# Routed-expert weight and bias prefetch on the sync queue: loads gated on a change of expert

A Trainium2 kernel in raw Bass, reviewed for correctness before it was run.

## The reference

~~~python
import numpy as np
import jax
import jax.numpy as jnp
def _softmax(x, axis=-1):
    return jax.nn.softmax(x, axis=axis)
def _gelu(x):
    return jax.nn.gelu(x, approximate=True)
def _silu(x):
    return jax.nn.silu(x)
def _sigmoid(x):
    return jax.nn.sigmoid(x)
def _layernorm(x, axis=-1, eps=1e-05):
    m = jnp.mean(x, axis=axis, keepdims=True)
    v = jnp.var(x, axis=axis, keepdims=True)
    return (x - m) / jnp.sqrt(v + eps)
def _scatter_add(tgt, idx, src, axis=0):
    return tgt.at[idx].add(src)
def _segment_sum(src, seg, n):
    return jax.ops.segment_sum(src, seg, n)
kernel_name = 'mk_prb_d1_jaxref_r4_463ead'
def setup_inputs(seed: int=0):
    np.random.seed(seed)
    _w = jnp.asarray
    def _L0_attn_setup():
        import jax, jax.numpy as jnp
        import numpy as np
        B, S, D, DV = (1, 1024, 256, 256)
        key = jax.random.key(seed)
        kq, kk, kv, ks, kp = jax.random.split(key, 5)
        return {'q': jax.random.normal(kq, (B, S, D), dtype=jnp.float32), 'k': jax.random.normal(kk, (B, S, D), dtype=jnp.float32), 'v': jax.random.normal(kv, (B, S, DV), dtype=jnp.float32), 'scale_factor': jax.random.normal(ks, (1,), dtype=jnp.float32), 'dropout_p': jax.random.uniform(kp, (1,), dtype=jnp.float32)}
    _L0_attn_in = _L0_attn_setup()
    def _L0_ffn_setup():
        import jax, jax.numpy as jnp
        import numpy as np
        import math
        N_EMBD = 256
        HIDDEN = 4 * N_EMBD
        N_EXPERTS = 8
        TOP_K = 2
        B, T = (4, 512)
        def new_gelu(x):
            c = math.sqrt(2.0 / math.pi)
            return 0.5 * x * (1.0 + jnp.tanh(c * (x + 0.044715 * x * x * x)))
        def _moe_forward(x, Wfc_s, bfc_s, Wproj_s, bproj_s, Wr, Wfc, bfc, Wproj, bproj):
            Bb, Tt, C = x.shape
            xf = x.reshape(Bb * Tt, C)
            N = Bb * Tt
            shared = new_gelu(xf @ Wfc_s + bfc_s) @ Wproj_s + bproj_s
            logits = xf @ Wr
            probs = jax.nn.softmax(logits, axis=-1)
            topk_p, topk_i = jax.lax.top_k(probs, TOP_K)
            topk_p = topk_p / jnp.sum(topk_p, axis=-1, keepdims=True)
            gate = jnp.zeros((N, N_EXPERTS), dtype=xf.dtype)
            gate = gate.at[jnp.arange(N)[:, None], topk_i].add(topk_p)
            routed = jnp.zeros_like(xf)
            for e in range(N_EXPERTS):
                h = new_gelu(xf @ Wfc[e] + bfc[e]) @ Wproj[e] + bproj[e]
                routed = routed + h * gate[:, e:e + 1]
            return (shared + routed).reshape(Bb, Tt, C)
        key = jax.random.key(seed)
        ks = jax.random.split(key, 10)
        s = 0.02
        return {'x': jax.random.normal(ks[0], (B, T, N_EMBD), dtype=jnp.float32), 'Wfc_s': jax.random.normal(ks[1], (N_EMBD, HIDDEN), dtype=jnp.float32) * s, 'bfc_s': jnp.zeros((HIDDEN,), dtype=jnp.float32), 'Wproj_s': jax.random.normal(ks[2], (HIDDEN, N_EMBD), dtype=jnp.float32) * s, 'bproj_s': jnp.zeros((N_EMBD,), dtype=jnp.float32), 'Wr': jax.random.normal(ks[3], (N_EMBD, N_EXPERTS), dtype=jnp.float32) * s, 'Wfc': jax.random.normal(ks[4], (N_EXPERTS, N_EMBD, HIDDEN), dtype=jnp.float32) * s, 'bfc': jnp.zeros((N_EXPERTS, HIDDEN), dtype=jnp.float32), 'Wproj': jax.random.normal(ks[5], (N_EXPERTS, HIDDEN, N_EMBD), dtype=jnp.float32) * s, 'bproj': jnp.zeros((N_EXPERTS, N_EMBD), dtype=jnp.float32)}
    _L0_ffn_in = _L0_ffn_setup()
    _d = {'L0_attn_q': _L0_attn_in['q'], 'L0_attn_k': _L0_attn_in['k'], 'L0_attn_v': _L0_attn_in['v'], 'L0_attn_scale_factor': _L0_attn_in['scale_factor'], 'L0_attn_dropout_p': _L0_attn_in['dropout_p'], 'L0_ffn_Wfc_s': _L0_ffn_in['Wfc_s'], 'L0_ffn_bfc_s': _L0_ffn_in['bfc_s'], 'L0_ffn_Wproj_s': _L0_ffn_in['Wproj_s'], 'L0_ffn_bproj_s': _L0_ffn_in['bproj_s'], 'L0_ffn_Wr': _L0_ffn_in['Wr'], 'L0_ffn_Wfc': _L0_ffn_in['Wfc'], 'L0_ffn_bfc': _L0_ffn_in['bfc'], 'L0_ffn_Wproj': _L0_ffn_in['Wproj'], 'L0_ffn_bproj': _L0_ffn_in['bproj']}
    _x0 = _d['L0_attn_q']
    _d['L0_attn_q'] = jax.random.normal(jax.random.fold_in(jax.random.key(seed), 1), (8, 512, 256), dtype=_x0.dtype)
    del _x0
    return _d
def reference(L0_attn_q, L0_attn_k, L0_attn_v, L0_attn_scale_factor, L0_attn_dropout_p, L0_ffn_Wfc_s, L0_ffn_bfc_s, L0_ffn_Wproj_s, L0_ffn_bproj_s, L0_ffn_Wr, L0_ffn_Wfc, L0_ffn_bfc, L0_ffn_Wproj, L0_ffn_bproj):
    def _L0_attn_ref(q, k, v, scale_factor, dropout_p):
        import jax, jax.numpy as jnp
        import numpy as np
        B, S, D, DV = (1, 1024, 256, 256)
        b, s, d = q.shape
        step = s // 4
        scale = q[:, ::step].reshape(b, -1)
        qk = jnp.einsum('bsd,btd->bst', q, k)
        scaled_qk = qk * scale[:, None, :]
        softmax_qk = jax.nn.softmax(scaled_qk, axis=-1)
        return jnp.einsum('bst,btv->bsv', softmax_qk, v)
    def _L0_ffn_ref(x, Wfc_s, bfc_s, Wproj_s, bproj_s, Wr, Wfc, bfc, Wproj, bproj):
        import jax, jax.numpy as jnp
        import numpy as np
        import math
        N_EMBD = 256
        HIDDEN = 4 * N_EMBD
        N_EXPERTS = 8
        TOP_K = 2
        B, T = (4, 512)
        def new_gelu(x):
            c = math.sqrt(2.0 / math.pi)
            return 0.5 * x * (1.0 + jnp.tanh(c * (x + 0.044715 * x * x * x)))
        def _moe_forward(x, Wfc_s, bfc_s, Wproj_s, bproj_s, Wr, Wfc, bfc, Wproj, bproj):
            Bb, Tt, C = x.shape
            xf = x.reshape(Bb * Tt, C)
            N = Bb * Tt
            shared = new_gelu(xf @ Wfc_s + bfc_s) @ Wproj_s + bproj_s
            logits = xf @ Wr
            probs = jax.nn.softmax(logits, axis=-1)
            topk_p, topk_i = jax.lax.top_k(probs, TOP_K)
            topk_p = topk_p / jnp.sum(topk_p, axis=-1, keepdims=True)
            gate = jnp.zeros((N, N_EXPERTS), dtype=xf.dtype)
            gate = gate.at[jnp.arange(N)[:, None], topk_i].add(topk_p)
            routed = jnp.zeros_like(xf)
            for e in range(N_EXPERTS):
                h = new_gelu(xf @ Wfc[e] + bfc[e]) @ Wproj[e] + bproj[e]
                routed = routed + h * gate[:, e:e + 1]
            return (shared + routed).reshape(Bb, Tt, C)
        return _moe_forward(x, Wfc_s, bfc_s, Wproj_s, bproj_s, Wr, Wfc, bfc, Wproj, bproj)
    x = L0_attn_q
    xn = _layernorm(x, axis=-1)
    x = x + _L0_attn_ref(xn, L0_attn_k, L0_attn_v, L0_attn_scale_factor, L0_attn_dropout_p) + _L0_ffn_ref(xn, L0_ffn_Wfc_s, L0_ffn_bfc_s, L0_ffn_Wproj_s, L0_ffn_bproj_s, L0_ffn_Wr, L0_ffn_Wfc, L0_ffn_bfc, L0_ffn_Wproj, L0_ffn_bproj)
    return x
_drawn_inputs = setup_inputs
def setup_inputs(seed=0):
    import zlib
    import numpy as np
    out = dict(_drawn_inputs(seed))
    spreads = {'L0_ffn_bfc_s': (0.0, 0.305),
     'L0_ffn_bproj_s': (0.0, 0.1),
     'L0_ffn_bfc': (0.0, 0.444),
     'L0_ffn_bproj': (0.0, 0.1)}
    factors = {}
    for name, (base, spread) in spreads.items():
        noise = np.random.default_rng([zlib.crc32(name.encode()), seed]).standard_normal(out[name].shape)
        drawn = base * np.exp(spread * noise) if base else spread * noise
        out[name] = jnp.asarray(drawn.astype(out[name].dtype))
    for name, factor in factors.items():
        out[name] = (out[name] * factor).astype(out[name].dtype)
    return out
~~~

## The kernel before

This version passed the check below.

Parts that the change does not touch are left out, as marked.

~~~python
from contextlib import ExitStack, contextmanager
import concourse.bass as bass
from concourse import mybir
TOKENS, D = 4096, 256
BATCH, QLEN, KEYS = 8, 512, 1024
HID, EXPERTS, TOP = 1024, 8, 2
P = 128
TILE = 256
SUB = TILE // P
DC = D // P
HC = HID // P
BANKS = 4
SHARED = TOKENS // TILE
UNIT = 64
UNIT_SHIFT = 6
UNITS = (TOKENS * TOP + EXPERTS * (UNIT - 1)) // UNIT
HALVES, QUARTERS = EXPERTS, EXPERTS - 1
FULLS = (UNITS - 2 * HALVES - QUARTERS) // 4
SMALL = HALVES + QUARTERS
ROUTED = FULLS + SMALL
Q0, MIXED = 2 * HALVES, 2 * SMALL
KINDS = ((0, 0, FULLS, TILE), (1, FULLS, FULLS + HALVES, P), (2, FULLS + HALVES, ROUTED, UNIT))
CAP = TOKENS + P
SPARE = EXPERTS * CAP
QT = TOKENS // P
KC = KEYS // P
KH = KC // 2
WS = 256.0
EPS = 1e-5
ROW = 2 * D
ROWX = ROW + 4
QUADS = 4
QW = ROW // QUADS
NA = 8
R0 = NA
S3 = NA + ROUTED
GATHERS = 4
WARM = 31
X_LOADS = ((0, 1), (1, 1), (2, 2), (4, 4), (8, 4), (12, 4))
def size_of(j):
    if j % 2 == 0 or j >= MIXED:
        return TILE
    return P if j < Q0 else UNIT
def moe_attention_block(nc, q, k, v, wfc_s, bfc_s, wproj_s, bproj_s, wr, wfc, bfc, wproj, bproj, out):
    f32, f16 = mybir.dt.float32, mybir.dt.float16
    i32, u32 = mybir.dt.int32, mybir.dt.uint32
    ALU = mybir.AluOpType
    ACT = mybir.ActivationFunctionType
    AX = mybir.AxisListType.X
    ds = bass.ds
    x_rows = q.rearrange("b s d -> (b s) d")
    out_rows = out.rearrange("b s d -> (b s) d")
# ... lines 53 to 58 left out
    def dram(name, shape, dt):
        return nc.dram_tensor(name, shape, dt, kind="Internal").ap()
    slots_x = dram("slots_x", (SPARE + TILE, ROWX), f16)
    tokens_y = dram("tokens_y", (TOP * TOKENS + TOP, D), f32)
    bias_e = dram("bias_e", (EXPERTS, D + 1), f32)
    key_scale = dram("key_scale", (SHARED, SUB * D), f32)
    wpack = dram("wpack", (EXPERTS * P, 4 * 2048), f16)
    k_pass = dram("k_pass", (KEYS, ROW), f16)
    bfct_d = dram("bfct_d", (P, EXPERTS * HC), f32)
    ctx = ExitStack()
    with ctx:
        def sb(name, shape, dt):
            return ctx.enter_context(nc.sbuf_tensor(name, shape, dt))
        def sem(name):
            return ctx.enter_context(nc.semaphore(name))
        def sem2(name):
            return [sem(name + "_even"), sem(name + "_odd")]
        def sb2(name, shape, dt):
            return [sb(name + str(n), shape, dt) for n in range(2)]
        ident_h = sb("ident_h", [P, P], f16)
        ident_f = sb("ident_f", [P, P], f32)
# ... lines 80 to 115 left out
        w_shared = sb2("w_shared", [P, 4096], f16)
        b_rows = sb("b_rows", [EXPERTS * HC + HC, P], f32)
        b_t = sb("b_t", [P, EXPERTS * HC + HC], f32)
        b_fc = sb2("b_fc", [P, HC], f32)
        b_pj = sb2("b_pj", [P, D + 1], f32)
        tail = sb2("tail", [P, SUB, 2], f32)
        to_i = sb2("to_i", [P, SUB], i32)
        b_pj_s = b_pj[0][0:EXPERTS, 0:D]
        b_both = sb("b_both", [EXPERTS, D + 1], f32)
        h32 = sb("h32", [P, HC, TILE], f32)
        h_split = sb2("h_split", [P, 2, HC, TILE], f16)
        cnt = sb("cnt", [P, EXPERTS], f32)
        cnt_i = sb("cnt_i", [P, EXPERTS], i32)
# ... lines 129 to 147 left out
        step_r = sb("step_r", [1, ROUTED], f32)
        tab_e = sb("tab_e", [1, ROUTED], i32)
        tab_x = sb("tab_x", [1, ROUTED], i32)
        tab_pad = sb("tab_pad", [1, EXPERTS], i32)
# ... lines 152 to 166 left out
        k_quad = [t[:, :].bitcast(f16).rearrange("p (t n) -> p t n", n=QW) for t in prob]
        w_fc = w_split
        w_pj = [t[:, :].bitcast(f16) for t in w_stage]
        k_split = [t[:, :, :, :].rearrange("p h c n -> p (h c n)").rearrange("p (c n) -> p c n", c=KH) for t in p_t]
        stages = [t[:, :] for t in w_stage] + [y_rows[:, :, :, :].rearrange("p g k d -> p (g k d)"),
# ... lines 172 to 174 left out
        ps_h = ctx.enter_context(nc.psum_tensor("ps_h", [P, BANKS * 512], f32))
        ps_v = ctx.enter_context(nc.psum_tensor("ps_v", [P, 1024], f32))
        ps_t = ctx.enter_context(nc.psum_tensor("ps_t", [P, 1024], f32))
# ... lines 178 to 182 left out
        def lg_ps(bank):
            return bank[:, 0:SUB * 2 * EXPERTS]
        def rk_ps(bank):
            return bank[:, 32:32 + SUB * EXPERTS]
        cn_ps = side[0][:, 48:48 + EXPERTS]
        bt_ps = misc[:, 128:128 + EXPERTS * HC + HC]
        s_const = sem("s_const")
        s_bias_in = sem("s_bias_in")
# ... lines 191 to 201 left out
        s_xs_in = sem2("s_xs_in")
        s_wfc_in = sem2("s_wfc_in")
        s_bfc_in = sem2("s_bfc_in")
        s_wpj_in = sem2("s_wpj_in")
        s_bpjx_in = sem2("s_bpjx_in")
        s_kv_in = sem2("s_kv_in")
        s_sc_in = sem2("s_sc_in")
# ... lines 209 to 236 left out
        s_row_tail = sem("s_row_tail")
        s_bias_e = sem("s_bias_e")
        s_wsc = sem("s_wsc")
        s_whi = sem("s_whi")
        s_wlo = sem("s_wlo")
        s_mm1 = sem("s_mm1")
        s_gelu = sem("s_gelu")
        s_hhi = sem("s_hhi")
        s_hlo = sem("s_hlo")
        s_mm2 = sem("s_mm2")
        s_ev = sem("s_ev")
        s_kv_hi = sem("s_kv_hi")
        s_kv_lo = sem("s_kv_lo")
# ... lines 250 to 267 left out
        LNA, RA, RB, TABLE = 5, 9, 6, 50
        CONSTS = 19
        COUNT_READ, PAD_ROWS = 5, 6
        def chain(eng, s, start):
# ... lines 272 to 274 left out
            def link(ins, wait=False):
                ins.then_inc(s, 1)
                at[0] = at[0] + 1
                if wait:
                    settle()
            return link, settle
        def wait_ge(eng, s, value):
            eng.wait_ge(s, value)
            eng.nop(nofuse=True)
        @contextmanager
        def pairs(eng, first, end):
            with eng.Fori(0, (end - first) // 2) as m:
                yield eng.snap(m * 2 + first)
        def nth(n, par, each=16):
            return (n - par) * (each // 2) + each
        def rows(ap, first, n):
            return ap[ds(first, n), :].rearrange("(a p) d -> p a d", p=P)
        JOBS = 2 * EXPERTS
        SLOW = 10
        def scale_slot(n):
            return 2 * n if n < SLOW else 2 * SLOW + (n - SLOW) + (n - SLOW) // 3
        def hi_slot(n):
            return 2 * n + 1 if n < SLOW else scale_slot(n)
        def lo_slot(n, half):
            return 2 * n + 2 + half if n < SLOW else scale_slot(n) + 2
        LATE = list(range(NA * SUB, QT)) + list(range(NA * SUB))
        SUMS = (range(0, 5), range(5, 10), range(10, 15), range(15, 20), range(20, 24), range(24, 28), range(28, 32), ())
        def scattered(j, par, mixed):
            if mixed:
                return j * 24 + par * 8
            return j * 32 - 16 * SMALL
        def x_half(i, hl):
            return x_split[i % 3][:, :, 0:ROW].rearrange("p a (f h c) -> p h a f c", h=2, c=DC)[:, hl]
        def k_half(h, hl):
            return k_split[h].rearrange("p k (f h c) -> p h k f c", h=2, c=DC)[:, hl]
        def k_rowwise(h):
            return prob[h][:, :].rearrange("p (k c f) -> p k f c", k=KH, c=DC)
        def by_chunk(t):
            return t[:, :, :].rearrange("p a (c f) -> p a f c", c=DC)
        HH = HID // 2
        def half_cols(w, h, at=0):
            return w[:, at:at + DC * HID].rearrange("p (c n) -> p c n", c=DC)[:, :, h * HH:(h + 1) * HH]
        block = ctx.enter_context(nc.Block())
        @block.sync
        def _(sp):
# ... lines 320 to 323 left out
            def load_job(n):
# ... lines 325 to 331 left out
                elif n == 3:
                    wait_ge(sp, s_hlo, BANKS * NA)
                else:
                    wait_ge(sp, s_wlo, 2 * (n - 2))
                if n < EXPERTS:
                    src = wfc_rows[n * D:(n + 1) * D, :].rearrange("(c p) n -> p c n", p=P)
                else:
                    src = wproj_rows[(n - EXPERTS) * HID:(n - EXPERTS + 1) * HID, :].rearrange("(c p) n -> p c n", p=P)
                sp.dma_start(stages[n % 4].rearrange("p (c n) -> p c n", c=DC if n < EXPERTS else HC), src
                             ).then_inc(s_w_in[n % 4], 16)
            def store_job(n):
                wait_ge(sp, s_wlo, 2 * (n + 2))
                if n < EXPERTS:
                    dst = wpack[n * P:(n + 1) * P, 0:4096]
                else:
                    dst = wpack[(n - EXPERTS) * P:(n - EXPERTS + 1) * P, 4096:8192]
                sp.dma_start(dst, splits[n % 4]).then_inc(s_w_out[n % 4], 16)
            def store_row(i):
                par = i % 2
# ... lines 351 to 353 left out
            def load_scale(b):
# ... lines 355 to 358 left out
                src = key_scale[2 * b:2 * b + 2, :].rearrange("r n -> (r n)")
                sp.dma_start(scale_b[b % 2][:, :], src.partition_broadcast(P)).then_inc(s_sc_in[b % 2], 16)
            load_x(0)
            for h in range(2):
                sp.dma_start(half_cols(w_stage[0], h),
                             wfc_s[:, h * HH:(h + 1) * HH].rearrange("(c p) n -> p c n", p=P)).then_inc(s_w0_in[h], 16)
            sp.dma_start(wr32[:, :, :], wr.rearrange("(c p) e -> p c e", p=P)).then_inc(s_wr_in, 16)
            sp.dma_start(b_rows[0:EXPERTS * HC, :], bfc_rows).then_inc(s_bias_in, 16)
            sp.dma_start(b_rows[EXPERTS * HC:, :], bfc_s_rows).then_inc(s_bias_in, 16)
            load_x(1)
            sp.dma_start(w_stage[1][:, :].rearrange("p (c n) -> p c n", c=HC),
                         wproj_s.rearrange("(c p) n -> p c n", p=P)).then_inc(s_wproj_in, 16)
            sp.dma_start(b_pj_s[:, :], bproj_s.partition_broadcast(EXPERTS)).then_inc(s_bpj_in, 16)
            sp.dma_start(b_both[:, 0:D], bproj).then_inc(s_bpj_in, 16)
            load_x(2)
            wait_ge(sp, s_const, CONSTS)
            for a in range(SUB):
                sp.dma_start(rows(slots_x, SPARE + a * P, P), zeros[:, :, :]).then_inc(s_pad, 16)
            store_row(0)
            for n in range(2):
                sp.dma_start(prob[n][:, :].rearrange("p (c n) -> p c n", c=KH), rows(k_rows, n * KH * P, KH * P)
                             ).then_inc(s_kv_in[0], 16)
            load_job(0)
            wait_ge(sp, s_bt, 1)
            sp.dma_start(bfct_d, b_t[:, 0:EXPERTS * HC]).then_inc(s_bt_out, 16)
            wait_ge(sp, s_bias, 1)
            sp.dma_start(bias_e, b_both[:, :]).then_inc(s_bias_e, 16)
            load_x(3)
            store_row(1)
            for i in range(1, NA):
                if i == 1:
                    load_scale(0)
                if i == 2:
                    sp.dma_start(v_stage, rows(v_rows, 0, KEYS)).then_inc(s_kv_in[1], 16)
                if i == 3:
                    load_x(4)
                if i == 4:
                    load_scale(1)
                if i == 5:
                    load_x(5)
                if i in (3, 4):
                    h = i - 3
                    wait_ge(sp, s_kv_lo, h + 1)
                    sp.dma_start(rows(k_pass, h * KH * P, KH * P), k_split[h]).then_inc(s_k_out[h], 16)
                if i in (4, 5):
                    h = i - 4
                    wait_ge(sp, s_k_out[h], 16)
                    for qd in range(QUADS):
                        src = k_pass[h * KH * P:(h + 1) * KH * P, qd * QW:(qd + 1) * QW].rearrange("(b t) f -> t b f", t=32)
                        sp.dma_start(k_quad[h][qd * 32:(qd + 1) * 32, :, :], src).then_inc(s_k_in[h], 16)
                store_row(i + 1)
                if i == 1:
                    load_job(1)
                if i == 6:
                    load_job(2)
            held = [sp.alloc_register(f"held{n}") for n in range(2)]
            other = [sp.alloc_register(f"other{n}") for n in range(2)]
            row_at = [sp.alloc_register(f"row_at{n}") for n in range(2)]
            def expert_of(j):
                return sp.value_load(tab_e[0:1, ds(j, 1)], min_val=0, max_val=EXPERTS - 1)
            def load_weights(j_par, e, dst, first_col, loaded, always):
                def load():
                    sp.dma_start(dst[:, :], wpack[ds(e * P, P), first_col:first_col + 4096]).then_inc(loaded, 16)
                if always:
                    load()
                else:
                    with sp.If(sp.snap(other[j_par]) != 0):
                        load()
                    with sp.Else():
                        sp.sem_inc(loaded, 16)
            def load_fc(j, par, first=False):
                if not first:
                    wait_ge(sp, s_mm1, BANKS * (R0 + j - 1))
                e = expert_of(j)
                if not first:
                    sp.reg_alu(other[par], held[par], e, ALU.subtract)
                sp.reg_mov(held[par], e)
                load_weights(par, e, w_fc[par], 0, s_wfc_in[par], first)
                if not first:
                    wait_ge(sp, s_gelu, BANKS * (R0 + j - 1))
                sp.dma_start(b_fc[par][:, :], bfct_d[:, ds(e * HC, HC)]).then_inc(s_bfc_in[par], 16)
            def load_pj(j, par, first=False):
                if not first:
                    wait_ge(sp, s_mm2, 2 * (R0 + j - 1))
                e = sp.snap(held[par], min_val=0, max_val=EXPERTS - 1)
                load_weights(par, e, w_pj[par], 4096, s_wpj_in[par], first)
                if not first:
                    wait_ge(sp, s_ev, 2 * (R0 + j - 1))
                if first:
                    wait_ge(sp, s_bias_e, 16)
                sp.dma_start(b_pj[par][:, :], bias_e[ds(e, 1), :].rearrange("e n -> (e n)").partition_broadcast(P)
                             ).then_inc(s_bpjx_in[par], 16)
            def load_slots(j, par, n, first=False):
                if not first:
                    wait_ge(sp, s_xt2, j - 1)
                r = sp.value_load(tab_x[0:1, ds(j, 1)], min_val=0, max_val=SPARE)
                sp.reg_mov(row_at[par], r)
                for qd in range(QUADS if first else QUADS // 2):
                    src = slots_x[ds(r, n), qd * QW:(qd + 1) * QW].rearrange("(b t) f -> t b f", t=32)
                    sp.dma_start(x_quad[par][qd * 32:(qd + 1) * 32, 0:n // 32, :], src).then_inc(s_xs_in[par], 16)
            def load_tail(j, par, n, first=False):
                if not first:
                    wait_ge(sp, s_to, j - 1)
                r = sp.snap(row_at[par], min_val=0, max_val=SPARE)
                p = min(n, P)
                sp.dma_start(tail[par][0:p, 0:n // p, :].bitcast(f16),
                             slots_x[ds(r, n), ROW:].rearrange("(a p) d -> p a d", p=p)).then_inc(s_tail[par], 16)
            for u in range(QT):
                k, phase = u // 3, u % 3
                i = NA + 1 + k
                if phase == 1 and i < SHARED:
                    store_row(i)
                if u == 0:
                    load_job(3)
                for n in range(JOBS):
                    if u == lo_slot(n, 1) + 1:
                        store_job(n)
                        if n + 4 < JOBS:
                            load_job(n + 4)
                if u % 4 == 2 and u // 4 + 2 < BATCH:
                    load_scale(u // 4 + 2)
                if u == 24:
                    wait_ge(sp, s_table, PAD_ROWS)
                    for e in range(EXPERTS):
                        first_pad = sp.value_load(tab_pad[0:1, e:e + 1], min_val=0, max_val=SPARE - P)
                        sp.dma_start(rows(slots_x, first_pad, P), zeros[:, :, :]).then_inc(s_pad, 16)
                    sp.dma_start(rows(slots_x, first_pad + P, P), zeros[:, :, :]).then_inc(s_pad, 16)
                if u == 27:
                    wait_ge(sp, s_table, TABLE)
                    wait_ge(sp, s_bt_out, 16)
                    for n in range(4):
                        wait_ge(sp, s_w_out[n], 16 * (EXPERTS // 4))
                    wait_ge(sp, s_w_out[0], 16 * (JOBS // 4))
                    load_fc(0, 0, first=True)
                    for par in range(2):
                        wait_ge(sp, s_scat[par], 32 * SHARED)
                    wait_ge(sp, s_pad, 16 * (EXPERTS + 1 + SUB))
# ... lines 496 to 504 left out
            def body2(j, par, slots=None, this=TILE):
                if j is not LAST:
                    load_fc(j + 1, 1 - par)
                load_tail(j, par, this, first=isinstance(j, int) and j == 1)
                if slots is not None:
                    load_slots(j + 2, par, slots)
                load_pj(j, par, first=isinstance(j, int) and j == 1)
            LAST = ROUTED - 1
            body2(1, 1, slots=P, this=P)
            body2(2, 0, slots=TILE)
            with pairs(sp, 3, Q0 - 1) as j:
                body2(j, 1, slots=P, this=P)
                body2(j + 1, 0, slots=TILE)
            body2(Q0 - 1, 1, slots=UNIT, this=P)
            body2(Q0, 0, slots=TILE)
            with pairs(sp, Q0 + 1, MIXED - 1) as j:
                body2(j, 1, slots=UNIT, this=UNIT)
                body2(j + 1, 0, slots=TILE)
            body2(MIXED - 1, 1, slots=TILE, this=UNIT)
            body2(MIXED, 0, slots=TILE)
            with pairs(sp, MIXED + 1, ROUTED - 2) as j:
                body2(j, 1, slots=TILE)
                body2(j + 1, 0, slots=TILE)
# ... lines 528 to 541 left out
            for g in range(SHARED - NA):
# ... lines 543 to 548 left out
                for a in range(SUB):
                    u = (NA + g) * SUB + a
                    wait_ge(sp, s_gated, 2 * LATE.index(u) + 2)
                    wait_ge(sp, s_ev, 2 * (S3 + g) + a + 1)
                    store_out(u)
            wait_ge(sp, s_out, 16 * QT)
        @block.gpsimd
        def _(pool):
# ... lines 557 to 590 left out
            def split_w_lo(m, piece):
                src, dst = stages[(m - 2) % 4], splits[(m - 2) % 4]
                if piece == 0:
                    wait_ge(pool, s_whi, m)
                at = piece * 1024
                g.tensor_tensor(dst[:, 2048 + at:3072 + at], src[:, at:at + 1024], dst[:, at:at + 1024],
                                ALU.subtract).then_inc(s_wlo, 1)
            def scatter(i):
# ... lines 599 to 631 left out
            def scatter_y(j, par, n=TILE, mixed=False, first=False):
                wait_ge(pool, s_to, j + 1)
                wait_ge(pool, s_ev, 2 * (R0 + j) + 2)
                p = min(n, P)
                for a in range(n // p):
                    if not first or a:
                        wait_ge(pool, s_y_out, scattered(j, par, mixed) + 16 * a)
                    g.indirect_dma_start(tokens_y, bass.IndirectOffsetOnAxis(ap=to_i[par][0:p, a:a + 1], axis=0),
                                         y_sb[par][0:p, a, :], None).then_inc(s_y_out, 16)
            scatter_y(0, 0, mixed=True, first=True)
            scatter_y(1, 1, P, mixed=True)
            with pairs(pool, 2, Q0) as j:
                scatter_y(j, 0, mixed=True)
                scatter_y(j + 1, 1, P, mixed=True)
            with pairs(pool, Q0, MIXED) as j:
                scatter_y(j, 0, mixed=True)
                scatter_y(j + 1, 1, UNIT, mixed=True)
            with pairs(pool, MIXED, ROUTED - 1) as j:
                scatter_y(j, 0)
                scatter_y(j + 1, 1)
            scatter_y(ROUTED - 1, 0)
        @block.scalar
        def _(act):
# ... lines 655 to 658 left out
            def split_w_hi(m):
                n = m - 2
                src, dst = stages[n % 4], splits[n % 4]
                act.wait_ge(s_wsc, m - 1)
                if n in (2, 3):
                    act.wait_ge(s_mm2, 2 * NA)
                if n >= 4:
                    act.wait_ge(s_w_out[n % 4], 16 * (n // 4))
                nc.scalar.copy(dst[:, 0:2048], src).then_inc(s_whi, 1)
            def split_x_hi(i):
                par = i % 2
# ... lines 670 to 674 left out
            def load_quads(j, par, n):
                act.wait_ge(s_xt2, j - 1)
                act.nop(nofuse=True)
                r = act.value_load(tab_x[0:1, ds(j, 1)], min_val=0, max_val=SPARE)
                for qd in range(QUADS // 2, QUADS):
                    src = slots_x[ds(r, n), qd * QW:(qd + 1) * QW].rearrange("(b t) f -> t b f", t=32)
                    act.dma_start(x_quad[par][qd * 32:(qd + 1) * 32, 0:n // 32, :], src).then_inc(s_xs_in[par], 16)
            def gelu(t, par, bias, first=False, n=TILE, banks=range(BANKS)):
                for b in banks:
                    act.wait_ge(s_mm1, BANKS * t + b + 1)
                    if not first:
                        act.wait_ge(s_hlo, BANKS * (t - 1) + b + 1)
                    for half in range(2):
                        hc = 2 * b + half
                        ins = nc.scalar.activation(h32[:, hc, 0:n], ps_h[:, hc * TILE:hc * TILE + n],
                                                   ACT.Gelu_apprx_tanh, bias=bias[:, hc:hc + 1], scale=1.0 / WS)
                    ins.then_inc(s_gelu, 1)
                    if b == 0 and not (isinstance(t, int) and t < 2):
                        act.wait_ge(s_mm2, 2 * (t - 1))
                    act.wait_ge(s_gelu, BANKS * t + b + 1)
                    nc.scalar.copy(h_split[par][:, 0, 2 * b:2 * b + 2, 0:n], h32[:, 2 * b:2 * b + 2, 0:n]).then_inc(s_hhi, 1)
            b_s = b_t[:, EXPERTS * HC:EXPERTS * HC + HC]
            act.wait_ge(s_const, CONSTS)
            nc.scalar.activation(gap_exp[:, 0:SUB], neg_half[:, :], ACT.Gelu_apprx_tanh).then_inc(s_warm, 1)
# ... lines 699 to 742 left out
            def step2(j, par, n=TILE, following=None):
                if following is not None:
                    load_quads(j + 2, par, following)
                act.wait_ge(s_bfc_in[par], nth(j, par))
                gelu(R0 + j, par, b_fc[par], n=n)
            exp(0)
            exp(1)
            for u in range(QT):
                p_hi(u)
                if u == 30:
                    act.wait_ge(s_bfc_in[0], 16)
                    act.wait_ge(s_wlo, 2 * (JOBS + 1))
                    act.wait_ge(s_w_out[2], 16 * (JOBS // 4))
                    gelu(R0, 0, b_fc[0], banks=(0, 1))
                if u % 3 == 1 and NA + 1 + u // 3 < SHARED:
                    split_x_hi(NA + 1 + u // 3)
# ... lines 759 to 765 left out
                if u == 24:
                    act.wait_ge(s_ra, RA * SHARED)
                    act.wait_ge(s_warm, 1)
                    nc.scalar.activation(gap_exp[:, :], gap_all[:, :], ACT.Exp, scale=1.0 / WS).then_inc(s_gexp, 1)
            gelu(R0, 0, b_fc[0], banks=(2, 3))
            load_quads(2, 0, TILE)
            act.wait_ge(s_w_out[3], 16 * (JOBS // 4))
            with pairs(act, 1, Q0 - 1) as j:
                step2(j, 1, P, following=P)
                step2(j + 1, 0, following=TILE)
            step2(Q0 - 1, 1, P, following=UNIT)
            step2(Q0, 0, following=TILE)
            with pairs(act, Q0 + 1, MIXED - 1) as j:
                step2(j, 1, UNIT, following=UNIT)
                step2(j + 1, 0, following=TILE)
            step2(MIXED - 1, 1, UNIT, following=TILE)
            step2(MIXED, 0, following=TILE)
            with pairs(act, MIXED + 1, ROUTED - 2) as j:
                step2(j, 1, following=TILE)
                step2(j + 1, 0, following=TILE)
# ... lines 786 to 791 left out
        def _(dve):
# ... lines 793 to 801 left out
            def front_a(stat=None, route=None, bank=misc):
                if stat is not None:
                    i, par = stat, stat % 2
                    lna, lna_settle = chain(dve, s_lna, i * LNA)
                    wait_x(i)
                    lna(ve.bn_stats(stats[:, 0, :], acc[:, i * SUB, :]))
                if route is not None:
                    r, rpar = route, route % 2
                    ra, ra_settle = chain(dve, s_ra, r * RA)
                    dve.wait_ge(s_logit, r + 1)
                    ra(ve.tensor_reduce(logits[:, :, :], lg_ps(bank).rearrange("p (a h e) -> p a e h", a=SUB, h=2), AX, ALU.add))
                if stat is not None:
                    lna(ve.bn_stats(stats[:, 1, :], acc[:, i * SUB + 1, :]))
                if route is not None:
                    ra_settle()
                    for a in range(SUB):
                        ra(ve.max(top_v[:, a, :], logits[:, a, :]))
                    ra_settle()
                    for a in range(SUB):
                        ra(ve.max_index(top_i[:, a, :], top_v[:, a, :], logits[:, a, :]))
                if stat is not None:
                    lna_settle()
                    for a in range(SUB):
                        lna(ve.bn_aggr(mean_var[par][:, a, :], stats[:, a, :]))
                if route is not None:
                    ra_settle()
                    exp_r = exp_all[:, r * SUB * TOP:(r + 1) * SUB * TOP]
                    ra(ve.tensor_copy(exp_r.rearrange("p (a k) -> p a k", a=SUB), top_i[:, :, 0:TOP]))
                if stat is not None:
                    lna_settle()
                    lna(ve.tensor_scalar(var_eps[par][:, :], mean_var[par][:, :, 1], EPS, None, ALU.add))
                if route is not None:
                    ra_settle()
                    ra(ve.tensor_tensor(chosen[:, :, :, :].rearrange("p a k e -> p (a k) e"),
# ... lines 836 to 873 left out
            def front_b(norm=None, split=None, route=None, bank=misc):
                if norm is not None:
                    normalize(norm)
                if route is not None:
                    slots_first(route, bank)
                if split is not None:
                    split_x_lo(split)
                if route is not None:
                    slots_rest(route)
            def split_h(t, par, n=TILE, banks=range(BANKS)):
                for b in banks:
                    dve.wait_ge(s_hhi, BANKS * t + b + 1)
                    ve.tensor_tensor(h_split[par][:, 1, 2 * b:2 * b + 2, 0:n], h32[:, 2 * b:2 * b + 2, 0:n],
                                     h_split[par][:, 0, 2 * b:2 * b + 2, 0:n], ALU.subtract).then_inc(s_hlo, 1)
            def evict_shared(i, t, part=None):
                for a in range(SUB) if part is None else (part,):
                    u = i * SUB + a
                    dve.wait_ge(s_mm2, 2 * t + a + 1)
                    ve.scalar_tensor_tensor(out=acc[:, u, :], in0=ps_y[a][:, :], scalar=1.0 / WS,
                                            in1=acc[:, u, :], op0=ALU.mult, op1=ALU.add).then_inc(s_ev, 1)
            front_a(stat=0)
            normalize(0)
# ... lines 896 to 1004 left out
            def tables(u):
# ... lines 1006 to 1060 left out
                if u == 26:
                    settle()
                    in_order(tab_e, step_e, EXPERTS - 1)
                    for kind, lo, hi, _each in KINDS:
                        link(ve.tensor_tensor(past_up[:, lo:hi, :], past[:, lo:hi, :],
# ... lines 1066 to 1075 left out
            def turn_slots(j, par, n=TILE):
                dve.wait_ge(s_xs_in[par], nth(j, par, 16 * QUADS))
                if not (isinstance(j, int) and j < 2):
                    dve.wait_ge(s_mm1, BANKS * (R0 + j - 1))
                ve.transpose(x_t[:, par, :, 0:n].rearrange("p c (b t) -> p b c t", t=32),
                             x_quad[par][:, 0:n // 32, :].rearrange("p b (r c) -> p b c r", r=32)).then_inc(s_xt2, 1)
            for u in range(QT):
# ... lines 1083 to 1105 left out
                if u == 31:
                    split_h(R0, 0, banks=(0, 1))
                tables(u)
            finish(QT - 2)
            finish(QT - 1)
            split_h(R0, 0, banks=(2, 3))
            def evict(t, par, bias, subs=SUB, first=False):
                for a in range(subs):
                    dve.wait_ge(s_mm2, 2 * t + a + 3 - subs)
                    ve.scalar_tensor_tensor(out=y_sb[par][:, a, :], in0=ps_y[a][:, :], scalar=1.0 / WS,
                                            in1=bias[:, 0:D], op0=ALU.mult, op1=ALU.add).then_inc(s_ev, SUB // subs)
            def rows_of(j, par, n=TILE, mixed=False):
                p = min(n, P)
                dve.wait_ge(s_bpjx_in[par], nth(j, par))
                dve.wait_ge(s_tail[par], nth(j, par))
                if not (isinstance(j, int) and j < 2):
                    dve.wait_ge(s_y_out, scattered(j - 1, 1 - par, mixed))
                ve.scalar_tensor_tensor(out=to_i[par][0:p, 0:n // p], in0=tail[par][0:p, 0:n // p, 0],
                                        scalar=b_pj[par][0:p, D:D + 1], in1=tail[par][0:p, 0:n // p, 1],
                                        op0=ALU.not_equal, op1=ALU.add).then_inc(s_to, 1)
            def evict2(j, par, n=TILE):
                evict(R0 + j, par, b_pj[par], SUB if n == TILE else 1, first=isinstance(j, int) and j < 2)
            def body2(j, par, prev=TILE, this=TILE, following=TILE, mixed=True):
                split_h(R0 + j, par, this, banks=(0, 1, 2))
                rows_of(j - 1, 1 - par, prev, mixed)
                turn_slots(j + 1, 1 - par, n=following)
# ... lines 1132 to 1165 left out
            for i in range(NA, SHARED):
# ... lines 1167 to 1170 left out
                else:
                    if i > NA + 1:
                        dve.wait_ge(s_gated, TOP * SUMS[i - NA - 1][0])
                    evict_shared(i - 1, t - 1)
                    dve.wait_ge(s_ev, 2 * t)
                    for p in SUMS[i - NA - 1]:
                        add_routed(p)
# ... lines 1178 to 1180 left out
        def _(pe):
            mm = nc.tensor.matmul
            TERMS = ((0, 0), (0, 1), (1, 0))
# ... lines 1184 to 1229 left out
            def up_banks(t, x, w, banks, cols=TILE):
                wv = w[:, :].rearrange("p (h c n) -> p h c n", h=2, c=DC)
                for b in banks:
                    if isinstance(t, int) and t == R0:
                        pe.wait_ge(s_mul, QT - 1 + b // 2)
                    elif not (isinstance(t, int) and t == 0):
                        pe.wait_ge(s_gelu, BANKS * (t - 1) + b + 1)
                    for hc in (2 * b, 2 * b + 1):
                        n = 0
# ... lines 1239 to 1243 left out
                    ins.then_inc(s_mm1, 1)
            def up_shared(i, t, banks=range(BANKS)):
                pe.wait_ge(s_xt, i + 1)
                up_banks(t, x_t[:, i, :, :], w_shared[0], banks)
            def down(t, par, w, subs=range(SUB), each=1):
                pe.wait_ge(s_hlo, BANKS * (t + 1))
                wv = w[:, :].rearrange("p (h c n) -> p h c n", h=2, c=HC)
                for a in subs:
                    if isinstance(t, int) and t == R0:
                        pe.wait_ge(s_fin, QT - 1 + a)
                    elif not (isinstance(t, int) and t == 0):
                        pe.wait_ge(s_ev, 2 * (t - 1) + a + 1)
                    n = 0
                    for wl, xl in TERMS:
# ... lines 1258 to 1302 left out
            def down_first(a, terms):
                wv = w_shared[1][:, :].rearrange("p (h c n) -> p h c n", h=2, c=HC)
                pe.wait_ge(s_hlo, BANKS)
                for n in terms:
                    wl, xl = TERMS[n]
# ... lines 1308 to 1329 left out
            def scores(u):
# ... lines 1331 to 1334 left out
                else:
                    pe.wait_ge(s_k_t, KC // 2)
                    pe.wait_ge(s_gelu, BANKS * (NA - 1) + 2 * par + 2)
                for half in range(2):
                    n = 0
# ... lines 1340 to 1368 left out
            def side_work(u):
# ... lines 1370 to 1372 left out
                if phase < 2 and i - 1 < SHARED:
                    if u < 2:
                        pe.wait_ge(s_ev, 2 * NA)
                    else:
                        pe.wait_ge(s_fin, u - 1)
# ... lines 1378 to 1385 left out
            def values(u):
                par = u % 2
                if u < 2:
                    pe.wait_ge(s_kv_lo, 3)
                    pe.wait_ge(s_ev, 2 * NA)
                else:
                    pe.wait_ge(s_fin, u - 1)
# ... lines 1393 to 1401 left out
                ins.then_inc(s_pv, 1)
            def up2(j, par, n=TILE, banks=range(BANKS)):
                pe.wait_ge(s_xt2, j + 1)
                pe.wait_ge(s_wfc_in[par], nth(j, par))
                up_banks(R0 + j, x_t[:, par, :, :], w_fc[par], banks, cols=n)
            def down2(j, par, n=TILE):
                pe.wait_ge(s_wpj_in[par], nth(j, par))
                if n == TILE:
                    down(R0 + j, par, w_pj[par])
# ... lines 1411 to 1446 left out
_INS = ["L0_attn_q", "L0_attn_k", "L0_attn_v", "L0_ffn_Wfc_s", "L0_ffn_bfc_s", "L0_ffn_Wproj_s", "L0_ffn_bproj_s",
        "L0_ffn_Wr", "L0_ffn_Wfc", "L0_ffn_bfc", "L0_ffn_Wproj", "L0_ffn_bproj"]
_OUTS = [((8, 512, 256), "float32")]
def kernel(**inputs):
# ... lines 1451 to 1456 left out
    for name in _INS:
        a = _np.ascontiguousarray(inputs[name])
        arrays[f"in_{name}_dram"] = a
        args.append(nc.dram_tensor(f"in_{name}_dram", a.shape, _mybir.dt.from_np(a.dtype), kind="ExternalInput").ap())
    for n, (shape, dtype) in enumerate(_OUTS):
        dt = _mybir.dt.from_np(_np.dtype(dtype))
        args.append(nc.dram_tensor(f"out_{n}_dram", shape, dt, kind="ExternalOutput").ap())
# ... lines 1464 to 1467 left out
~~~

## The change

Consecutive jobs of one parity often belong to the same expert, and the kernel already skips the weight reload in that case. This version extends the skip to the two bias loads, so that `b_fc` and `b_pj` stay in SBUF along with the weights. One helper, `load_changed`, runs a job's loads under a single `If`, or credits every semaphore of the group with 16 in the `Else`. This removes small DMAs, and waits on the sync queue, for each repeated expert.

~~~diff
--- before.py
+++ after.py
@@ -410,45 +410,48 @@
                 if i == 1:
                     load_job(1)
                 if i == 6:
                     load_job(2)
+            def expert_of(j):
+                return sp.value_load(tab_e[0:1, ds(j, 1)], min_val=0, max_val=EXPERTS - 1)
             held = [sp.alloc_register(f"held{n}") for n in range(2)]
             other = [sp.alloc_register(f"other{n}") for n in range(2)]
             row_at = [sp.alloc_register(f"row_at{n}") for n in range(2)]
-            def expert_of(j):
-                return sp.value_load(tab_e[0:1, ds(j, 1)], min_val=0, max_val=EXPERTS - 1)
-            def load_weights(j_par, e, dst, first_col, loaded, always):
-                def load():
-                    sp.dma_start(dst[:, :], wpack[ds(e * P, P), first_col:first_col + 4096]).then_inc(loaded, 16)
-                if always:
-                    load()
+            def load_changed(par, loads, sems, first):
+                if first:
+                    loads()
                 else:
-                    with sp.If(sp.snap(other[j_par]) != 0):
-                        load()
+                    with sp.If(sp.snap(other[par]) != 0):
+                        loads()
                     with sp.Else():
-                        sp.sem_inc(loaded, 16)
+                        for s in sems:
+                            sp.sem_inc(s, 16)
             def load_fc(j, par, first=False):
                 if not first:
                     wait_ge(sp, s_mm1, BANKS * (R0 + j - 1))
                 e = expert_of(j)
                 if not first:
                     sp.reg_alu(other[par], held[par], e, ALU.subtract)
                 sp.reg_mov(held[par], e)
-                load_weights(par, e, w_fc[par], 0, s_wfc_in[par], first)
-                if not first:
-                    wait_ge(sp, s_gelu, BANKS * (R0 + j - 1))
-                sp.dma_start(b_fc[par][:, :], bfct_d[:, ds(e * HC, HC)]).then_inc(s_bfc_in[par], 16)
+                def loads():
+                    sp.dma_start(w_fc[par][:, :], wpack[ds(e * P, P), 0:4096]).then_inc(s_wfc_in[par], 16)
+                    if not first:
+                        wait_ge(sp, s_gelu, BANKS * (R0 + j - 1))
+                    sp.dma_start(b_fc[par][:, :], bfct_d[:, ds(e * HC, HC)]).then_inc(s_bfc_in[par], 16)
+                load_changed(par, loads, (s_wfc_in[par], s_bfc_in[par]), first)
             def load_pj(j, par, first=False):
                 if not first:
                     wait_ge(sp, s_mm2, 2 * (R0 + j - 1))
+                else:
+                    wait_ge(sp, s_bias_e, 16)
                 e = sp.snap(held[par], min_val=0, max_val=EXPERTS - 1)
-                load_weights(par, e, w_pj[par], 4096, s_wpj_in[par], first)
-                if not first:
-                    wait_ge(sp, s_ev, 2 * (R0 + j - 1))
-                if first:
-                    wait_ge(sp, s_bias_e, 16)
-                sp.dma_start(b_pj[par][:, :], bias_e[ds(e, 1), :].rearrange("e n -> (e n)").partition_broadcast(P)
-                             ).then_inc(s_bpjx_in[par], 16)
+                def loads():
+                    sp.dma_start(w_pj[par][:, :], wpack[ds(e * P, P), 4096:8192]).then_inc(s_wpj_in[par], 16)
+                    if not first:
+                        wait_ge(sp, s_ev, 2 * (R0 + j - 1))
+                    sp.dma_start(b_pj[par][:, :], bias_e[ds(e, 1), :].rearrange("e n -> (e n)").partition_broadcast(P)
+                                 ).then_inc(s_bpjx_in[par], 16)
+                load_changed(par, loads, (s_wpj_in[par], s_bpjx_in[par]), first)
             def load_slots(j, par, n, first=False):
                 if not first:
                     wait_ge(sp, s_xt2, j - 1)
                 r = sp.value_load(tab_x[0:1, ds(j, 1)], min_val=0, max_val=SPARE)
~~~

## The check

The check is the build for the chip, then a run in the instruction-level simulator with its race detector on. The run must end, and the outputs must be finite and agree with the reference within bounds. The ways it can end:

A. it passes
B. a data race: two accesses to the same memory (SBUF, PSUM or DRAM) that nothing orders, a PSUM bank conflict among them
C. a semaphore race: a wait that different increments can meet, or an increment or clear that is not ordered with a wait and can change what the wait sees
D. deadlock or hang: instructions wait on each other for ever, whether the build finds the cycle, the simulator stops, or the run times out
E. NaN or inf turns up in an output or on the way
F. wrong values: finite, but they differ from the reference by more than the check allows
G. a read of memory that was never written or still holds another tile's data, or an access out of bounds
H. the build refuses the kernel: no space, an operand or instruction that the hardware rules do not allow, or a check of the builder such as low-precision accumulation
I. the chip stops the program with an error

## The review, before the run

**Shape of the change.** `load_fc` and `load_pj` each put two DMAs in `loads()`. The `Else` adds 16 to both semaphores. The waits that guard the bias buffers, `wait_ge(sp, s_gelu, ...)` and `wait_ge(sp, s_ev, ...)`, now exist only on the `If` path. A buffer that is not rewritten needs no such guard. The remaining question is whether those waits also ordered the semaphore increments.

**Counts.** Each job adds exactly 16 to `s_wfc_in`, `s_bfc_in`, `s_wpj_in` and `s_bpjx_in` on either path. `nth(n, par)` is 8n+16 for even n and 8n+8 for odd n, so totals match and no wait starves. The waits kept inside `If` are the old ones, so no new cycle appears.

**Data in the buffers.** On the `If` path, `b_fc[par]` is overwritten after the gelu of job j-2, and `b_pj[par]` after its eviction. On the `Else` path the bytes are already the right expert's. `other[par]` is set in `load_fc(j)` and still holds at `load_pj(j)`, because the call in between writes `other[1 - par]`. The first `bias_e` read still follows `s_bias_e`. Safe.

**`s_wfc_in`, `s_wpj_in`.** The credit follows `s_mm1` or `s_mm2` of job j-2. PE could only finish that job after passing its wait on the same semaphore. Ordered, as before.

**`s_bpjx_in`.** The consumer is `rows_of(j-2)`, and `s_mm2` of j-2 does not imply it. However, `body2` calls `load_tail(j)` before `load_pj(j)`, and it does `wait_ge(sp, s_to, j - 1)`. The count j-1 is reached only when `rows_of(j-2)` has passed `dve.wait_ge(s_bpjx_in[par], ...)`. Ordered by that line.

**`s_bfc_in`, least trusted.** The consumer is ACT, in `step2`: `act.wait_ge(s_bfc_in[par], nth(j, par))`, then gelu. Before the change, load j's increment came from a DMA issued after `s_gelu >= BANKS * (R0 + j - 1)`. That count proves ACT had passed its wait for job j-2.

In the `Else`, the credit now follows only `s_mm1 >= BANKS * (R0 + j - 1)`. The first matmul of j-2 needs `s_xt2`, `s_wfc_in` and, through `up_banks`, the gelu of j-3. It never needs the bias of j-2 or ACT's wait for it. Other earlier SP waits do not help:
- `load_slots(j)` waits for `s_xt2` of j-2, a DVE transpose.
- `load_tail(j-1)` comes after `load_fc(j)`; the earlier `load_tail(j-2)` reaches only `rows_of(j-4)`.
- `load_pj(j-2)` reaches `s_mm2` of j-4.

Suppose job 6 changes expert and job 8 keeps it. `s_bfc_in[0]` stands at 48 and job 6's bias DMA is to bring it to 64, which ACT awaits. The weight DMA is separate, and the Trainium skill's DMA page states that completion is not FIFO per issuing engine. PE can therefore finish job 6's `s_mm1` with the bias still in flight. SP then runs `sem_inc(s, 16)`, giving 48+16 = 64 with no bias bytes landed.

ACT's wait for 64 can thus be met by the DMA's increments, by SP's, or by a mixture. In real timing the small bias load almost certainly lands first, so values would probably be right. No semaphore path orders it, though, and a race detector looks for exactly that.

The pattern should occur. ROUTED is 43 and FULLS is 28 over 8 experts, with fifteen full tiles at even j from 0 to 28. Repeats within a parity are the reason for the `If`, so a DMA load followed by a credited one is expected.

**Build.** `If`/`Else`, `sem_inc` and dynamic DMAs inside them were used before. The register-valued waits now inside `If` reuse expressions already evaluated outside it.

**Numerics.** Unchanged.

Chances: A 0.13, B 0.06, C 0.74, D 0.02, E 0.01, F 0.01, G 0.01, H 0.02, I 0.00.

Forecast: C.

## The result

The version failed with a semaphore race.

~~~text
SemaphoreRace: Activation (I-11914) waits for semaphore $131 s_bfc_in_odd >= 48, which can be met by SP (I-940) (incremented it to 48) and also by SP (I-943) (incremented it to 64): on hardware the wait may pass after either.
~~~

## The repair

A later version passed the same check. Against the failing version:

~~~diff
--- before.py
+++ after.py
@@ -410,53 +410,60 @@
                 if i == 1:
                     load_job(1)
                 if i == 6:
                     load_job(2)
             def expert_of(j):
                 return sp.value_load(tab_e[0:1, ds(j, 1)], min_val=0, max_val=EXPERTS - 1)
             held = [sp.alloc_register(f"held{n}") for n in range(2)]
             other = [sp.alloc_register(f"other{n}") for n in range(2)]
             row_at = [sp.alloc_register(f"row_at{n}") for n in range(2)]
-            def load_changed(par, loads, sems, first):
-                if first:
-                    loads()
-                else:
-                    with sp.If(sp.snap(other[par]) != 0):
-                        loads()
-                    with sp.Else():
-                        for s in sems:
-                            sp.sem_inc(s, 16)
             def load_fc(j, par, first=False):
                 if not first:
                     wait_ge(sp, s_mm1, BANKS * (R0 + j - 1))
                 e = expert_of(j)
                 if not first:
                     sp.reg_alu(other[par], held[par], e, ALU.subtract)
                 sp.reg_mov(held[par], e)
-                def loads():
+                def load():
                     sp.dma_start(w_fc[par][:, :], wpack[ds(e * P, P), 0:4096]).then_inc(s_wfc_in[par], 16)
                     if not first:
                         wait_ge(sp, s_gelu, BANKS * (R0 + j - 1))
                     sp.dma_start(b_fc[par][:, :], bfct_d[:, ds(e * HC, HC)]).then_inc(s_bfc_in[par], 16)
-                load_changed(par, loads, (s_wfc_in[par], s_bfc_in[par]), first)
+                if first:
+                    load()
+                else:
+                    with sp.If(sp.snap(other[par]) != 0):
+                        load()
+                    with sp.Else():
+                        sp.sem_inc(s_wfc_in[par], 16)
+                        wait_ge(sp, s_gelu, BANKS * (R0 + j - 1))
+                        sp.sem_inc(s_bfc_in[par], 16)
             def load_pj(j, par, first=False):
                 if not first:
                     wait_ge(sp, s_mm2, 2 * (R0 + j - 1))
                 else:
                     wait_ge(sp, s_bias_e, 16)
                 e = sp.snap(held[par], min_val=0, max_val=EXPERTS - 1)
-                def loads():
+                def load():
                     sp.dma_start(w_pj[par][:, :], wpack[ds(e * P, P), 4096:8192]).then_inc(s_wpj_in[par], 16)
                     if not first:
                         wait_ge(sp, s_ev, 2 * (R0 + j - 1))
                     sp.dma_start(b_pj[par][:, :], bias_e[ds(e, 1), :].rearrange("e n -> (e n)").partition_broadcast(P)
                                  ).then_inc(s_bpjx_in[par], 16)
-                load_changed(par, loads, (s_wpj_in[par], s_bpjx_in[par]), first)
+                if first:
+                    load()
+                else:
+                    with sp.If(sp.snap(other[par]) != 0):
+                        load()
+                    with sp.Else():
+                        sp.sem_inc(s_wpj_in[par], 16)
+                        wait_ge(sp, s_ev, 2 * (R0 + j - 1))
+                        sp.sem_inc(s_bpjx_in[par], 16)
             def load_slots(j, par, n, first=False):
                 if not first:
                     wait_ge(sp, s_xt2, j - 1)
                 r = sp.value_load(tab_x[0:1, ds(j, 1)], min_val=0, max_val=SPARE)
                 sp.reg_mov(row_at[par], r)
                 for qd in range(QUADS if first else QUADS // 2):
                     src = slots_x[ds(r, n), qd * QW:(qd + 1) * QW].rearrange("(b t) f -> t b f", t=32)
                     sp.dma_start(x_quad[par][qd * 32:(qd + 1) * 32, 0:n // 32, :], src).then_inc(s_xs_in[par], 16)
             def load_tail(j, par, n, first=False):
~~~

## Which parts matter

Each of these was run through the same check:

- the repair without its part at lines 419 to 427 (from `def load_changed(par, loads, sems, first):`) of the failing version: passed the check

## Why

The fault is in the `Else` of `load_changed`, in `for s in sems:` / `sp.sem_inc(s, 16)`, as called from `load_fc` with `(s_wfc_in[par], s_bfc_in[par])`. Before the change, `wait_ge(sp, s_gelu, BANKS * (R0 + j - 1))` ran ahead of the bias increment in every call without `first`. The change moved that wait into `loads()`, so the new credit of the bias semaphore runs without it. The wait protected `b_fc` from an early overwrite. It also kept one job's increment behind ACT's wait for the job before it of the same parity.

**The message in numbers.** For odd jobs `nth(n, 1)` is 8(n-1)+16, so `s_bfc_in_odd >= 48` is the wait for job 5. Each odd job adds 16: job 1 brings 16, job 3 brings 32, job 5 brings 48 and job 7 brings 64. The two increments named are therefore those of jobs 5 and 7.

Both come from one loop body on SP. `pairs(sp, 3, Q0 - 1)` calls `body2(j + 1, 0, ...)`, which calls `load_fc(j + 2, 1)`: job 5 at j = 3 and job 7 at j = 5. That body contains only two increments of this semaphore, the bias DMA and the `sem_inc`. The two instruction numbers differ, and a DMA for job 7 would have followed the `s_gelu` wait. So I-943 reads as job 7's credit and I-940 as job 5's bias DMA.

**What SP has waited for when it credits job 7.** `load_fc(7)` waits for `s_mm1 >= 4 * (8 + 6) = 56`, the end of job 5's up matmuls. In `up2` and `up_banks`, those need `s_xt2`, `s_wfc_in` and the gelu of job 4. They do not need ACT's wait on `s_bfc_in` for job 5. ACT may still stand before that wait when the count reaches 64. The bias DMA of job 5 may also still be in flight, with SP's 16 making up the 48.

**The repair.** In the new `Else` of `load_fc`, `sp.sem_inc(s_wfc_in[par], 16)` stays where it was. `wait_ge(sp, s_gelu, BANKS * (R0 + j - 1))` now precedes `sp.sem_inc(s_bfc_in[par], 16)`. For job 7 the wait is for 56. Job 5 is t = 13, and its last bank brings `s_gelu` to 4 * 13 + 4 = 56. ACT reaches that only after passing the wait for 48, which in turn can now be completed only by job 5's own increment. This is a cure: it restores a real order.

The weight credit needs no such wait, since `s_mm1` of job j-2 already proves that PE passed its wait on `s_wfc_in`.

Removing `load_changed` has nothing to do with the result. The repair without that part passed the check.

**Not settled.** No run separates the `load_fc` half from the `load_pj` half, where `s_ev` now precedes the `s_bpjx_in` credit. By the code shown, that credit was already ordered: `load_tail(j)` waits for `s_to >= j - 1` before `load_pj(j)`, and `rows_of(j-2)` waits on `s_bpjx_in` before it raises `s_to`. The `load_fc` half alone should therefore suffice (not run). The message also does not show whether the even semaphore would have been reported next.

## On a chip

It could do harm: SP's credit can complete the count while the bias DMA of the earlier job is still in flight, and ACT's gelu would then read a stale or partly written `b_fc`. This rests on the code and on the Trainium skill's DMA page, which warns that when two DMAs in flight share a semaphore, the later one's increments can satisfy the wait for the earlier. It is improbable in time, since the up matmuls have to finish before a few KiB of bias land, and no run on a chip is shown.

## The review in hindsight

The review was right in letter and in cause. The deciding step was to ask whether the relocated waits "also ordered the semaphore increments", and then to trace each credit back to its consumer. For `s_bfc_in` it wrote that the first matmul of job j-2 "never needs the bias of j-2 or ACT's wait for it", which is the missing order. Treating the four semaphores separately also mattered: by the code, the lost `s_ev` wait is harmless for `s_bpjx_in`, where `load_tail` supplies the order.

One argument was narrower than the case reported. That a credit follows a load was supported by "fifteen full tiles at even j", with jobs 6 and 8 as the example. The tool's wait is job 5's, on the odd semaphore, and the increments are those of jobs 5 and 7, which are half-size jobs that this count does not cover. The mechanism is the same for both parities, so the forecast did not suffer.

## What to carry to other kernels

When a change makes a load conditional and credits its semaphore on the skipped path, check what the old waits ordered besides the buffer. A wait that guards an overwrite may also be the only thing keeping one increment behind the consumer's wait for the previous one. Check each credited semaphore against its own consumer: here the matmul count ordered the weight credit, which PE consumes, but not the bias credit, which ACT consumes. Equal totals on both branches do not show that a given wait is met by its own increment.
